# A change to a kernel

A Trainium2 kernel in raw Bass. Each change is traced through the code before it is run; then its result is given, and at the end why.

## The inputs

The reference program's inputs, by name, type and shape:

~~~text
x: float32 [16, 512, 256]
adj: float32 [16, 512, 512]
L0_gnn_W1: float32 [256, 256]
L0_gnn_b1: float32 [256]
L0_gnn_W2: float32 [256, 256]
L0_gnn_b2: float32 [256]
L0_gnn_W3: float32 [256, 256]
L0_gnn_b3: float32 [256]
L1_gnn_Wq: float32 [256, 256]
L1_gnn_bq: float32 [256]
L1_gnn_Wk: float32 [256, 256]
L1_gnn_bk: float32 [256]
L1_gnn_Wv: float32 [256, 256]
L1_gnn_bv: float32 [256]
L1_gnn_Wo: float32 [256, 256]
L1_gnn_bo: float32 [256]
~~~

## The kernel

This version passes the check below.

~~~python
from contextlib import ExitStack
import numpy as np
import concourse.bass as bass
from concourse import mybir
F32 = mybir.dt.float32
F32R = mybir.dt.float32r
ALU = mybir.AluOpType
ACT = mybir.ActivationFunctionType
P = 128
HEADS = 8
EPS = 1e-5
ADJ_T, AX, H1, S2, H2, S3, OUT3, X_T, K0, Q0, V, K1, Q1 = 0, 4, 6, 8, 10, 12, 14, 18, 20, 21, 22, 24, 25
JOBS = 26
JOB_BANKS = 3
BANK = [(j + (j >= X_T)) % JOB_BANKS for j in range(JOBS)]
PARTS = [2 if j in (AX, AX + 1, H2, H2 + 1) else 1 for j in range(JOBS)]
PLAN = {
    0: [(0, 0), (1, 0)], 1: [(2, 0), (3, 0)],
    2: [(AX, 0)], 3: [(AX, 1)], 5: [(AX + 1, 0)], 6: [(AX + 1, 1)],
    7: [(H1, 0)], 8: [(H1 + 1, 0)],
    10: [(S2, 0)], 11: [(S2 + 1, 0)],
    12: [(H2, 0)], 14: [(H2, 1)], 15: [(H2 + 1, 0)], 16: [(H2 + 1, 1)],
    18: [(S3, 0)], 19: [(S3 + 1, 0)],
    20: [(OUT3, 0)], 21: [(OUT3 + 1, 0)], 22: [(OUT3 + 2, 0)], 23: [(OUT3 + 3, 0)],
    25: [(X_T, 0), (X_T + 1, 0)],
    26: [(K0, 0)], 27: [(Q0, 0)], 28: [(V, 0)], 29: [(V + 1, 0)], 30: [(K1, 0)], 31: [(Q1, 0)],
}
assert [x for i in sorted(PLAN) for x in PLAN[i]] == [(j, k) for j in range(JOBS) for k in range(PARTS[j])]
RELU_JOBS = (H1, H1 + 1, H2, H2 + 1)
VECTOR_ONLY = (*range(OUT3, X_T), V, V + 1)
SCALAR_JOBS = [j for j in range(JOBS) if j not in VECTOR_ONLY]
EXP_LAG, TRANSPOSE_LAG = 1, 4
RINV_LAG, PV_LAG, CTX_LAG, WO_LAG, Y2_LAG, STATS2_LAG, NORM2_LAG = 6, 9, 9, 10, 11, 11, 12
NORM1_LAG = 1
SPLIT_X_SLOTS, LO_OF_X_SLOTS = (9, 13), (11, 14, 17, 18)
RESIDUAL_SLOTS, X_WITH_BIAS_SLOTS = (6, 10, 12, 15), (25, 26, 27, 29)
QKVO = ((1, 7, 12), (0, 10, 15), (2, 25, 26), (3, 25, 27))
GCN_SLOT, BIAS_SLOT = 1, 3
DRAIN_SLOTS = NORM2_LAG - 3
def gcn_attention_kernel(nc, x, adj, W1, b1, W2, b2, W3, b3, Wq, bq, Wk, bk, Wv, bv, Wo, bo, out):
    B, N, F = x.shape
    NT, FC = N // P, F // P
    DH = F // HEADS
    GROUP = P // DH
    GROUPS = HEADS // GROUP
    SLOTS = HEADS * NT
    STEPS = SLOTS // GROUP
    TERMS = P // DH
    assert (NT, FC, DH, GROUP, GROUPS, TERMS) == (4, 2, 32, 4, 2, 4)
    SCORE_SCALE = 2.0 * DH ** -0.5
    STACK_DMAS = 2 * TERMS
    MASKED = 4
    ACT_COPIES = 3
    x_v = x.rearrange("b (t p) f -> b p t f", p=P)
    adj_v = adj.rearrange("b (t p) m -> b p t m", p=P)
    out_v = out.rearrange("b (t p) f -> b p t f", p=P)
    with ExitStack() as ctx:
        def sb(name, shape, dt=F32):
            return ctx.enter_context(nc.sbuf_tensor(name, shape, dt))
        def sem(name):
            return ctx.enter_context(nc.semaphore(name))
        ident = sb("ident", [P, P])
        adj_in = sb("adj_in", [P, NT, N])
        mask = sb("mask", [P, NT, N])
        adjT = [sb(f"adjT_{k}", [P, NT, N], F32R) for k in "hl"]
        x_in = sb("x_in", [P, NT, F])
        xs = [sb(f"xs_{k}", [P, NT, F], F32R) for k in "hl"]
        xb = sb("xb", [P, NT, F])
        prod = [sb(f"prod_{k}", [P, NT * F], F32R) for k in "hl"]
        hid = sb("hid", [P, FC, N])
        hids = [sb(f"hids_{k}", [P, FC, N], F32R) for k in "hl"]
        y1 = sb("y1", [P, 2, 2, F])
        xn = sb("xn", [P, NT, F])
        res = sb("res", [P, NT, F])
        qk = {t: [sb(f"{t}_{k}", [P, GROUPS, N], F32R) for k in "hl"] for t in "qk"}
        stack = {t: sb(f"{t}_stack", [P, HEADS, N], F32R) for t in "qk"}
        v_new = sb("v_new", [P, NT, F])
        v_use = sb("v_use", [P, NT, F])
        masked = sb("masked", [P, MASKED, N])
        probs = sb("probs", [P, 4, N])
        probsT = sb("probsT", [P, 2, GROUP, N])
        ctxT = sb("ctxT", [P, GROUPS, NT, P])
        rinvT = sb("rinvT", [P, P])
        y2 = sb("y2", [P, 2, F])
        out_sb = sb("out_sb", [P, 2, F])
        w_gcn = [sb(f"w_gcn_{k}", [P, 3, FC, F], F32R) for k in "hl"]
        w_qkv = [sb(f"w_qkv_{k}", [P, 3, FC, F], F32R) for k in "hl"]
        w_o = sb("w_o", [P, FC, F])
        b_cols = sb("b_cols", [P, 4, FC])
        b_rows = sb("b_rows", [P, 3, F])
        rowmax = sb("rowmax", [P, GROUP])
        shift = sb("shift", [P, GROUP])
        rowsum = sb("rowsum", [P, 2, GROUP])
        rinv = sb("rinv", [P, 2, GROUP])
        rinv_wide = sb("rinv_wide", [P, P])
        stats1 = sb("stats1", [P, 2, 2, 6])
        mv1 = sb("mv1", [P, 2, 2, 2])
        ve1 = sb("ve1", [P, 2, 2])
        rstd1 = sb("rstd1", [P, 2, 2])
        stats2 = sb("stats2", [P, 2, 6])
        mv2 = sb("mv2", [P, 2, 2])
        ve2 = sb("ve2", [P, 2, 1])
        rstd2 = sb("rstd2", [P, 2, 1])
        minus_half = sb("minus_half", [P, 2])
        staged = probsT[:, :, :, :].rearrange("p a h n -> p (a h n)")[:, 0:7 * FC * F]\
            .rearrange("p (w c f) -> p w c f", w=7, c=FC)
        b_staged = masked[0:2 * FC, :, 0:P]
        b_by_feature = masked[0:2 * FC, 0, P:2 * P]
        def ps(name):
            return ctx.enter_context(nc.psum_tensor(name, [P, N], F32))
        score_ps = [ps("score0"), ps("score1")]
        turn_ps = [ps("turn0"), ps("turn1")]
        ctx_ps = ps("ctx_ps")
        ctx_acc, rinv_ps, wo_ps = ctx_ps[:, 0:P], ctx_ps[:, P:2 * P], ctx_ps[:, 2 * P:2 * P + F]
        job_ps = [ps(f"job{k}") for k in range(JOB_BANKS)]
        w_ps, b_ps = (score_ps[0], turn_ps[0], turn_ps[1], ctx_ps), score_ps[1]
        gcn_loaded, b_loaded, w_loaded = sem("gcn_loaded"), sem("b_loaded"), sem("w_loaded")
        ident_zero, ident_ready = sem("ident_zero"), sem("ident_ready")
        gcn_hi, gcn_ready = sem("gcn_hi"), sem("gcn_ready")
        b_ordered, b_turned, b_ready = sem("b_ordered"), sem("b_turned"), sem("b_ready")
        w_turned, w_hi, w_ready = sem("w_turned"), sem("w_hi"), sem("w_ready")
        x_loaded, adj_loaded = sem("x_loaded"), sem("adj_loaded")
        mask_loaded = [sem(f"mask_loaded{t}") for t in range(NT)]
        stack_ready = [sem(f"stack_ready{g}") for g in range(GROUPS)]
        v_ready = [sem(f"v_ready{g}") for g in range(GROUPS)]
        out_stored = [sem(f"out_stored{k}") for k in range(2)]
        x_hi, x_lo, xb_ready, res_ready = sem("x_hi"), sem("x_lo"), sem("xb_ready"), sem("res_ready")
        job_made, job_hi, job_done = sem("job_made"), sem("job_hi"), sem("job_done")
        hid_hi = sem("hid_hi")
        stats1_ready, mv1_ready = sem("stats1_ready"), sem("mv1_ready")
        ve1_ready, rstd1_ready, xn_ready = sem("ve1_ready"), sem("rstd1_ready"), sem("xn_ready")
        scores_made, masked_ready, shift_ready = sem("scores_made"), sem("masked_ready"), sem("shift_ready")
        probs_ready, turned = sem("probs_ready"), sem("turned")
        copied_act, copied_dve = sem("copied_act"), sem("copied_dve")
        rinv_raw, rinv_ready, pv_made, rinvT_ready, ctx_ready = (
            sem("rinv_raw"), sem("rinv_ready"), sem("pv_made"), sem("rinvT_ready"), sem("ctx_ready"))
        wo_made, y2_ready, stats2_ready, mv2_ready = (
            sem("wo_made"), sem("y2_ready"), sem("stats2_ready"), sem("mv2_ready"))
        ve2_ready, rstd2_ready, out_ready = sem("ve2_ready"), sem("rstd2_ready"), sem("out_ready")
        def exists(graph):
            b, off = graph
            return not isinstance(b, int) or 0 <= b + off < B
        def due(graph, per_graph, count):
            b, off = graph
            n = b * per_graph + (off * per_graph + count)
            return None if isinstance(n, int) and n <= 0 else n
        def held(eng, value):
            return eng.to_reg(value) if value is not None and not isinstance(value, int) else value
        def ago(b, slot, lag):
            return ((b, 0), slot - lag) if slot >= lag else ((b, -1), slot - lag + SLOTS)
        def iterations(eng, iteration, last_looped):
            iteration(-1)
            iteration(0)
            with eng.Fori(1, last_looped + 1) as b:
                iteration(b)
            for b in range(last_looped + 1, B):
                iteration(b)
            iteration(B)
        def starting(b):
            return isinstance(b, int) and b == -1
        def slots(b):
            return range(DRAIN_SLOTS if isinstance(b, int) and b == B else SLOTS)
        def jobs_in(slot):
            return [j for j, part in PLAN.get(slot, []) if part == PARTS[j] - 1]
        def last_in_bank(j):
            return max(k if k < j else k - JOBS for k in range(JOBS) if k != j and BANK[k] == BANK[j])
        def scalar_count(j):
            return sum(k <= j for k in SCALAR_JOBS)
        def act_copies(slot):
            return ACT_COPIES * (slot // GROUP) + min(slot % GROUP, ACT_COPIES)
        def split_target(j):
            if j < AX:
                return [t[:, j, :] for t in adjT]
            if j < H1:
                return [t[:, (j - AX) * N:(j - AX + 1) * N] for t in prod]
            if S2 <= j < H2:
                return [t[:, (j - S2) * N:(j - S2 + 1) * N] for t in prod]
            if S3 <= j < OUT3:
                return [t[:, (j - S3) * N:(j - S3 + 1) * N] for t in prod]
            if X_T <= j < K0:
                return [t[:, j - X_T, :] for t in hids]
            raise ValueError(j)
        block = ctx.enter_context(nc.Block())
        @block.sync
        def _(sp):
            sp.dma_start(x_in[:], x_v[0]).then_inc(x_loaded, 16)
            sp.dma_start(adj_in[:], adj_v[0]).then_inc(adj_loaded, 16)
            for n, w in enumerate((W1, W2, W3)):
                sp.dma_start(staged[:, n, :, :], w.rearrange("(c p) f -> p c f", p=P)).then_inc(gcn_loaded, 16)
            for n, v in enumerate((b1, b2, bq, bk)):
                sp.dma_start(b_staged[FC * (n % 2):FC * (n % 2 + 1), n // 2, :], v.rearrange("(c p) -> c p", p=P)).then_inc(b_loaded, 16)
            for n, v in enumerate((b3, bv, bo)):
                sp.dma_start(b_rows[:, n, :], v.partition_broadcast(P)).then_inc(b_loaded, 16)
            for n, w in enumerate((Wq, Wk, Wv, Wo)):
                sp.dma_start(staged[:, 3 + n, :, :], w.rearrange("(c p) f -> p c f", p=P)).then_inc(w_loaded, 16)
            def load_adj(b):
                if exists((b, 2)):
                    n = held(sp, due((b, 1), JOBS, ADJ_T + NT))
                    sp.wait_ge(ident_ready, 1)
                    sp.wait_ge(job_made, n)
                    sp.dma_start(adj_in[:], adj_v[b + 2]).then_inc(adj_loaded, 16)
            def load_x(b):
                if exists((b, 3)):
                    for used in (x_lo, xb_ready):
                        n = held(sp, due((b, 2), NT, NT))
                        sp.wait_ge(ident_ready, 1)
                        sp.wait_ge(used, n)
                    sp.dma_start(x_in[:], x_v[b + 3]).then_inc(x_loaded, 16)
            def load_mask(b, t):
                if exists((b, 1)):
                    if (n := held(sp, due((b, 0), SLOTS, SLOTS - (NT - 1 - t) * GROUP))) is not None:
                        sp.wait_ge(ident_ready, 1)
                        sp.wait_ge(masked_ready, n)
                    sp.dma_start(mask[:, t, :], adj_v[b + 1, :, t, :]).then_inc(mask_loaded[t], 16)
            def stack_group(b, g, t):
                if exists((b, 1)):
                    n = held(sp, due((b, 1), JOBS, {"k": (K0, K1), "q": (Q0, Q1)}[t][g] + 1))
                    sp.wait_ge(ident_ready, 1)
                    sp.wait_ge(job_done, n)
                    if (n := held(sp, due((b, 0), SLOTS, SLOTS // GROUPS * (g + 1)))) is not None:
                        sp.wait_ge(ident_ready, 1)
                        sp.wait_ge(scores_made, n)
                    for term in range(TERMS):
                        part = qk[t][term % 2 if t == "q" else term // 2]
                        sp.dma_start(
                            stack[t][DH * term:DH * (term + 1), GROUP * g:GROUP * (g + 1), :].bitcast(F32),
                            part[:, g, :].bitcast(F32)).then_inc(stack_ready[g], 16)
            def copy_v(b, g):
                if exists((b, 1)):
                    n = held(sp, due((b, 1), JOBS, V + 2))
                    sp.wait_ge(ident_ready, 1)
                    sp.wait_ge(job_done, n)
                    if (n := held(sp, due((b, 0), STEPS, NT * (g + 1)))) is not None:
                        sp.wait_ge(ident_ready, 1)
                        sp.wait_ge(pv_made, n)
                    cols = slice(g * P, (g + 1) * P)
                    sp.dma_start(v_use[:, :, cols], v_new[:, :, cols]).then_inc(v_ready[g], 16)
            def store(graph, t):
                if exists(graph):
                    b, off = graph
                    n = held(sp, due(graph, NT, t + 1))
                    sp.wait_ge(ident_ready, 1)
                    sp.wait_ge(out_ready, n)
                    sp.dma_start(out_v[b + off, :, t, :], out_sb[:, t % 2, :]).then_inc(out_stored[t % 2], 16)
            def iteration(b):
                load_mask_of_previous = not isinstance(b, int) or b >= 0
                if load_mask_of_previous:
                    stack_group(b - 1, 1, "k")
                    store((b, -1), 1)
                    stack_group(b - 1, 1, "q")
                    load_mask(b - 1, NT - 1)
                    store((b, -1), 2)
                load_adj(b)
                if load_mask_of_previous:
                    copy_v(b - 1, 1)
                    store((b, -1), 3)
                if isinstance(b, int) and b == B:
                    return
                load_mask(b, 0)
                load_mask(b, 1)
                stack_group(b, 0, "k")
                stack_group(b, 0, "q")
                load_mask(b, 2)
                store((b, 0), 0)
                copy_v(b, 0)
                load_x(b)
            load_x(-2)
            iterations(sp, iteration, B - 4)
            for k in range(2):
                n = held(sp, due((B - 1, 0), 16 * NT // 2, 16 * NT // 2))
                sp.wait_ge(ident_ready, 1)
                sp.wait_ge(out_stored[k], n)
        @block.tensor
        def _(pe):
            def three(dst, lhs, rhs, chunks, part=0, parts=1, sources=None):
                for c in range(chunks // parts * part, chunks // parts * (part + 1)):
                    if sources is not None:
                        graph, of_chunk = sources
                        pe.wait_ge(job_done, due(graph, JOBS, of_chunk[c] + 1))
                    for i, j in ((0, 0), (0, 1), (1, 0)):
                        last = pe.matmul(dst, lhs(i, c), rhs(j, c), start=(c == 0 and i + j == 0),
                                         stop=(c == chunks - 1 and i == 1))
                return last
            axT_part = [t[:].rearrange("p (c n) -> p c n", c=FC) for t in prod]
            sup_part = [t[:].rearrange("p (t f) -> p t f", t=NT) for t in prod]
            def turn_weights(n, w):
                pe.wait_ge(w_loaded, 16 * 4)
                for e in range(FC):
                    for c in range(FC):
                        last = pe.transpose(w_ps[n][:, (FC * e + c) * P:(FC * e + c + 1) * P],
                                            staged[:, 3 + w, c, e * P:(e + 1) * P], ident[:])
                last.then_inc(w_turned, 1)
            def turn_biases():
                pe.wait_ge(b_loaded, 16 * 7)
                pe.transpose(b_ps[:, 0:2 * FC], b_staged[:, 0, :], ident[0:2 * FC, 0:2 * FC])
                pe.wait_ge(b_ordered, 1)
                pe.transpose(b_ps[:, 2 * FC:4 * FC], b_by_feature,
                             ident[0:2 * FC, 0:2 * FC]).then_inc(b_turned, 1)
            def job(b, j, part):
                graph = (b, 1)
                if not exists(graph):
                    return
                bank = job_ps[BANK[j]]
                if part == 0 and (n := due(graph, JOBS, last_in_bank(j) + 1)) is not None:
                    pe.wait_ge(job_done, n)
                if j == ADJ_T:
                    pe.wait_ge(adj_loaded, due(graph, 16, 16))
                if starting(b):
                    for layer, first in enumerate((H1, S2, S3)):
                        if j == first:
                            pe.wait_ge(gcn_ready, layer + 1)
                    for n, first in enumerate((K0, Q0, V)):
                        if j == first:
                            pe.wait_ge(w_ready, FC * (n + 1))
                by_chunk = {AX: (0, 1, 2, 3), H1: (AX, AX + 1), S2: (H1, H1 + 1), H2: (S2, S2, S2 + 1, S2 + 1),
                            S3: (H2, H2 + 1), OUT3: (S3, S3, S3 + 1, S3 + 1), K0: (X_T, X_T + 1)}.get(j)
                sources = None if by_chunk is None else (graph, by_chunk)
                if j < AX:
                    for t in range(NT):
                        last = pe.transpose(bank[:, t * P:(t + 1) * P],
                                            adj_in[:, t, j * P:(j + 1) * P], ident[:])
                elif j < H1:
                    if j == AX and part == 0:
                        pe.wait_ge(x_hi, due(graph, 2, 2))
                        pe.wait_ge(x_lo, due(graph, NT, NT))
                    f = j - AX
                    last = three(bank[:], lambda i, m: xs[i][:, m, f * P:(f + 1) * P],
                                 lambda i, m: adjT[i][:, m, :], NT, part, PARTS[j], sources)
                elif j < S2:
                    f = j - H1
                    last = three(bank[:], lambda i, c: w_gcn[i][:, 0, c, f * P:(f + 1) * P],
                                 lambda i, c: axT_part[i][:, c, :], FC, sources=sources)
                elif j < H2 or S3 <= j < OUT3:
                    layer = 1 if j < H2 else 2
                    for t in range(2):
                        n = 2 * (j - (S2 if j < H2 else S3)) + t
                        last = three(bank[:, t * F:(t + 1) * F],
                                     lambda i, c: hids[i][:, c, n * P:(n + 1) * P],
                                     lambda i, c: w_gcn[i][:, layer, c, :], FC, sources=sources)
                elif j < S3:
                    f = j - H2
                    last = three(bank[:], lambda i, m: sup_part[i][:, m, f * P:(f + 1) * P],
                                 lambda i, m: adjT[i][:, m, :], NT, part, PARTS[j], sources)
                elif j < X_T:
                    n = j - OUT3
                    last = three(bank[:, 0:F],
                                 lambda i, m: adjT[i][:, m, n * P:(n + 1) * P],
                                 lambda i, m: sup_part[i][:, m, :], NT, sources=sources)
                elif j < K0:
                    for t in range(NT):
                        if j == X_T:
                            pe.wait_ge(xn_ready, due(graph, NT, t + 1))
                        last = pe.transpose(bank[:, t * P:(t + 1) * P],
                                            xn[:, t, (j - X_T) * P:(j - X_T + 1) * P], ident[:])
                elif j in (V, V + 1):
                    for t in range(2):
                        n = 2 * (j - V) + t
                        last = three(bank[:, t * F:(t + 1) * F],
                                     lambda i, c: hids[i][:, c, n * P:(n + 1) * P],
                                     lambda i, c: w_qkv[i][:, 2, c, :], FC)
                else:
                    g = 0 if j < V else 1
                    w = 0 if j in (Q0, Q1) else 1
                    last = three(bank[:], lambda i, c: w_qkv[i][:, w, c, g * P:(g + 1) * P],
                                 lambda i, c: hids[i][:, c, :], FC, sources=sources)
                if part == PARTS[j] - 1:
                    last.then_inc(job_made, 1)
            def scores(b, i):
                graph = (b, 0)
                if not exists(graph):
                    return
                step, h = divmod(i, GROUP)
                g, t = divmod(step, NT)
                if i % (SLOTS // GROUPS) == 0:
                    pe.wait_ge(stack_ready[g], due(graph, 16 * STACK_DMAS, 16 * STACK_DMAS))
                if (n := due(graph, SLOTS, i - 1)) is not None:
                    pe.wait_ge(masked_ready, n)
                head = GROUP * g + h
                pe.matmul(score_ps[i % 2][:], stack["q"][:, head, t * P:(t + 1) * P],
                          stack["k"][:, head, :], start=True, stop=True).then_inc(scores_made, 1)
            def turn(b, i):
                graph, k = ago(b, i, TRANSPOSE_LAG)
                if not exists(graph):
                    return
                pe.wait_ge(probs_ready, due(graph, SLOTS, k + 1))
                if (k - 2) % GROUP < ACT_COPIES:
                    if (n := due(graph, ACT_COPIES * STEPS, act_copies(k - 1))) is not None:
                        pe.wait_ge(copied_act, n)
                else:
                    if (n := due(graph, STEPS, (k - 1) // GROUP)) is not None:
                        pe.wait_ge(copied_dve, n)
                for c in range(NT):
                    last = pe.transpose(turn_ps[k % 2][:, c * P:(c + 1) * P],
                                        probs[:, k % 4, c * P:(c + 1) * P], ident[:])
                last.then_inc(turned, 1)
            def context(b, i):
                if (i - PV_LAG) % GROUP:
                    return
                graph, k = ago(b, i, PV_LAG)
                if not exists(graph):
                    return
                step = k // GROUP
                g, t = divmod(step, NT)
                pe.wait_ge(copied_act, due(graph, ACT_COPIES * STEPS, ACT_COPIES * (step + 1)))
                pe.wait_ge(copied_dve, due(graph, STEPS, step + 1))
                if t == 0:
                    pe.wait_ge(v_ready[g], due(graph, 16, 16))
                if (n := due(graph, STEPS, step)) is not None:
                    pe.wait_ge(ctx_ready, n)
                if (n := due(graph, NT, max(step - NT, 0))) is not None:
                    pe.wait_ge(y2_ready, n)
                for c in range(NT):
                    for h in range(GROUP):
                        col = g * P + DH * h
                        pe.matmul(ctx_acc[DH * h:DH * (h + 1), :], v_use[:, c, col:col + DH],
                                  probsT[:, step % 2, h, c * P:(c + 1) * P],
                                  start=(c == 0), stop=(c == NT - 1), tile_position=(0, DH * h))
                pe.wait_ge(rinv_ready, due(graph, STEPS, step + 1))
                pe.transpose(rinv_ps, rinv_wide[:], ident[:]).then_inc(pv_made, 1)
            def out_product(b, i):
                if (i - WO_LAG) % GROUP:
                    return
                graph, k = ago(b, i, WO_LAG)
                step = k // GROUP
                g, t = divmod(step, NT)
                if not exists(graph) or g != GROUPS - 1:
                    return
                pe.wait_ge(ctx_ready, due(graph, STEPS, step + 1))
                if isinstance(b, int) and b == 0:
                    pe.wait_ge(w_ready, 3 * FC + 1)
                for e in range(FC):
                    last = pe.matmul(wo_ps, ctxT[:, e, t, :], w_o[:, e, :], start=(e == 0), stop=(e == FC - 1))
                last.then_inc(wo_made, 1)
            def iteration(b):
                for i in slots(b):
                    if starting(b):
                        for n, (w, turn_slot, _) in enumerate(QKVO):
                            if i == turn_slot:
                                turn_weights(n, w)
                    scores(b, i)
                    turn(b, i)
                    context(b, i)
                    out_first = K0 in jobs_in(i)
                    if out_first:
                        out_product(b, i)
                    for j, part in PLAN.get(i, []):
                        job(b, j, part)
                    if not out_first:
                        out_product(b, i)
                    if starting(b) and i == BIAS_SLOT:
                        turn_biases()
            pe.wait_ge(ident_ready, 1)
            iterations(pe, iteration, B - 2)
        @block.scalar
        def _(act):
            def copy_turned(b, i):
                graph, k = ago(b, i, TRANSPOSE_LAG)
                step, h = divmod(k, GROUP)
                if not exists(graph) or h >= ACT_COPIES:
                    return
                act.wait_ge(turned, due(graph, SLOTS, k + 1))
                if (n := due(graph, STEPS, step - 1)) is not None:
                    act.wait_ge(pv_made, n)
                act.activation(probsT[:, step % 2, h, :], turn_ps[k % 2][:], ACT.Copy).then_inc(copied_act, 1)
            def exponentials(b, i):
                graph, k = ago(b, i, EXP_LAG)
                if not exists(graph):
                    return
                step, h = divmod(k, GROUP)
                act.wait_ge(shift_ready, due(graph, SLOTS, k + 1))
                if (n := due(graph, SLOTS, k - 3)) is not None:
                    act.wait_ge(turned, n)
                if h == 0 and (n := due(graph, STEPS, step - 1)) is not None:
                    act.wait_ge(rinv_raw, n)
                act.activation(probs[:, k % 4, :], masked[:, k % MASKED, :], ACT.Exp, bias=shift[:, h:h + 1],
                               scale=SCORE_SCALE, accum_out=rowsum[:, step % 2, h:h + 1]).then_inc(probs_ready, 1)
            def job(b, j):
                graph = (b, 1)
                if not exists(graph) or j in VECTOR_ONLY:
                    return
                bank = job_ps[BANK[j]][:]
                act.wait_ge(job_made, due(graph, JOBS, j + 1))
                if starting(b) and j == H1:
                    act.wait_ge(b_ready, 1)
                if j in RELU_JOBS:
                    layer, f = (0, j - H1) if j < S2 else (1, j - H2)
                    if (n := due(graph, JOBS, S2 if layer else H2 + 2 - JOBS)) is not None:
                        act.wait_ge(job_done, n)
                    act.activation(hid[:, f, :], bank, ACT.Relu, bias=b_cols[:, layer, f:f + 1]).then_inc(job_hi, 1)
                elif j in (K0, Q0, K1, Q1):
                    g = 0 if j < V else 1
                    t = "q" if j in (Q0, Q1) else "k"
                    if (n := due(graph, 16 * STACK_DMAS, 0)) is not None:
                        act.wait_ge(stack_ready[g], n)
                    act.activation(qk[t][0][:, g, :], bank, ACT.Identity,
                                   bias=b_cols[:, 2 + (t == "k"), g:g + 1]).then_inc(job_hi, 1)
                else:
                    act.activation(split_target(j)[0], bank, ACT.Copy).then_inc(job_hi, 1)
            def split_x(b, k):
                graph = (b, 2)
                if exists(graph):
                    act.wait_ge(x_loaded, due(graph, 16, 16))
                    if (n := due((b, 1), JOBS, AX + 2)) is not None:
                        act.wait_ge(job_made, n)
                    half = slice(2 * k, 2 * k + 2)
                    act.activation(xs[0][:, half, :], x_in[:, half, :], ACT.Copy).then_inc(x_hi, 1)
            def iteration(b):
                for i in slots(b):
                    copy_turned(b, i)
                    exponentials(b, i)
                    if i in SPLIT_X_SLOTS:
                        split_x(b, SPLIT_X_SLOTS.index(i))
                    for j in jobs_in(i):
                        job(b, j)
                    if starting(b) and i == GCN_SLOT:
                        act.wait_ge(gcn_loaded, 16 * 3)
                        for layer in range(3):
                            act.activation(w_gcn[0][:, layer, :, :], staged[:, layer, :, :],
                                           ACT.Copy).then_inc(gcn_hi, 1)
            for k in range(2):
                split_x(-2, k)
            iterations(act, iteration, B - 3)
        @block.vector
        def _(dve):
            def split_weights(n, w):
                turned_w = w_ps[n][:].rearrange("p (e f) -> p e f", e=FC)
                dve.wait_ge(w_turned, n + 1)
                if w == 3:
                    dve.tensor_copy(w_o[:], turned_w).then_inc(w_ready, 1)
                    return
                for e in range(FC):
                    order = "p (g h d) -> p g d h" if w < 2 else "p (g h d) -> p g h d"
                    hi, lo = (w_qkv[i][:, w, e, :].rearrange("p (g a b) -> p g a b", g=GROUPS,
                                                             a=DH if w < 2 else GROUP) for i in range(2))
                    src = turned_w[:, e, :].rearrange(order, g=GROUPS, h=GROUP)
                    dve.tensor_copy(hi, src).then_inc(w_hi, 1)
                    dve.wait_ge(w_hi, FC * n + e + 1)
                    dve.tensor_tensor(lo, src, hi.bitcast(F32), ALU.subtract).then_inc(w_ready, 1)
            def order_biases():
                dve.wait_ge(b_loaded, 16 * 7)
                dve.tensor_copy(b_by_feature.rearrange("n (d h) -> n d h", h=GROUP),
                                b_staged[:, 1, :].rearrange("n (h d) -> n d h", h=GROUP)).then_inc(b_ordered, 1)
            def keep_biases():
                dve.wait_ge(b_turned, 1)
                dve.tensor_copy(b_cols[:].rearrange("p n c -> p (n c)"), b_ps[:, 0:4 * FC]).then_inc(b_ready, 1)
            def mask_scores(b, i):
                graph = (b, 0)
                if not exists(graph):
                    return
                t = i // GROUP % NT
                made = held(dve, due(graph, SLOTS, i + 1))
                used = held(dve, due(graph, SLOTS, i + 1 - MASKED))
                loaded = held(dve, due(graph, 16, 16))
                dve.wait_ge(ident_ready, 1)
                dve.wait_ge(scores_made, made)
                if used is not None:
                    dve.wait_ge(probs_ready, used)
                if i % GROUP == 0 and i < SLOTS // GROUPS:
                    dve.wait_ge(mask_loaded[t], loaded)
                dve.tensor_tensor_reduce(masked[:, i % MASKED, :], score_ps[i % 2][:], mask[:, t, :], 1.0,
                                         float(np.finfo(np.float32).min), ALU.mult, ALU.max,
                                         rowmax[:, i % GROUP:i % GROUP + 1]).then_inc(masked_ready, 1)
            def copy_turned(b, i):
                graph, k = ago(b, i, TRANSPOSE_LAG)
                step, h = divmod(k, GROUP)
                if not exists(graph) or h < ACT_COPIES:
                    return
                dve.wait_ge(turned, due(graph, SLOTS, k + 1))
                if (n := due(graph, STEPS, step - 1)) is not None:
                    dve.wait_ge(pv_made, n)
                dve.tensor_copy(probsT[:, step % 2, h, :], turn_ps[k % 2][:]).then_inc(copied_dve, 1)
            def reciprocals(b, i):
                if (i - RINV_LAG) % GROUP:
                    return
                graph, k = ago(b, i, RINV_LAG)
                if not exists(graph):
                    return
                step = k // GROUP
                dve.wait_ge(probs_ready, due(graph, SLOTS, GROUP * (step + 1)))
                dve.reciprocal(rinv[:, step % 2, :], rowsum[:, step % 2, :]).then_inc(rinv_raw, 1)
            def widen_reciprocals(b, i):
                if (i - RINV_LAG) % GROUP:
                    return
                graph, k = ago(b, i, RINV_LAG)
                if not exists(graph):
                    return
                step = k // GROUP
                dve.wait_ge(rinv_raw, due(graph, STEPS, step + 1))
                if (n := due(graph, STEPS, step)) is not None:
                    dve.wait_ge(pv_made, n)
                dve.tensor_copy(rinv_wide[:].rearrange("p (h d) -> p h d", h=GROUP),
                                rinv[:, step % 2, :].unsqueeze(2).to_broadcast([P, GROUP, DH]))\
                    .then_inc(rinv_ready, 1)
            def copy_reciprocals(b, i):
                if (i - CTX_LAG) % GROUP:
                    return
                graph, k = ago(b, i, CTX_LAG)
                if not exists(graph):
                    return
                step = k // GROUP
                g, t = divmod(step, NT)
                dve.wait_ge(pv_made, due(graph, STEPS, step + 1))
                dve.tensor_copy(rinvT[:], rinv_ps).then_inc(rinvT_ready, 1)
            def normalise_context(b, i):
                if (i - CTX_LAG) % GROUP:
                    return
                graph, k = ago(b, i, CTX_LAG)
                if not exists(graph):
                    return
                step = k // GROUP
                g, t = divmod(step, NT)
                dve.wait_ge(rinvT_ready, due(graph, STEPS, step + 1))
                dve.tensor_tensor(ctxT[:, g, t, :], ctx_acc, rinvT[:], ALU.mult).then_inc(ctx_ready, 1)
            def residual2(b, i):
                if (i - Y2_LAG) % GROUP:
                    return
                graph, k = ago(b, i, Y2_LAG)
                g, t = divmod(k // GROUP, NT)
                if not exists(graph) or g != GROUPS - 1:
                    return
                dve.wait_ge(wo_made, due(graph, NT, t + 1))
                dve.wait_ge(res_ready, due(graph, NT, NT))
                dve.tensor_tensor(y2[:, t % 2, :], wo_ps, res[:, t, :], ALU.add).then_inc(y2_ready, 1)
            def moments2(b, i):
                if (i - STATS2_LAG) % GROUP:
                    return
                graph, k = ago(b, i, STATS2_LAG)
                g, t = divmod(k // GROUP, NT)
                if not exists(graph) or g != GROUPS - 1:
                    return
                dve.wait_ge(y2_ready, due(graph, NT, t + 1))
                dve.bn_stats(stats2[:, t % 2, :], y2[:, t % 2, :]).then_inc(stats2_ready, 1)
            def variance2(b, i):
                if (i - STATS2_LAG) % GROUP:
                    return
                graph, k = ago(b, i, STATS2_LAG)
                g, t = divmod(k // GROUP, NT)
                if not exists(graph) or g != GROUPS - 1:
                    return
                n = held(dve, due(graph, NT, t + 1))
                dve.wait_ge(ident_ready, 1)
                dve.wait_ge(stats2_ready, n)
                dve.bn_aggr(mv2[:, t % 2, :], stats2[:, t % 2, :]).then_inc(mv2_ready, 1)
            def normalise2(b, i):
                if (i - NORM2_LAG) % GROUP:
                    return
                graph, k = ago(b, i, NORM2_LAG)
                g, t = divmod(k // GROUP, NT)
                if not exists(graph) or g != GROUPS - 1:
                    return
                dve.wait_ge(rstd2_ready, due(graph, NT, t + 1))
                if (n := due(graph, 16 * NT // 2, 16 * (t // 2))) is not None:
                    dve.wait_ge(out_stored[t % 2], n)
                dve.tensor_scalar(out_sb[:, t % 2, :], y2[:, t % 2, :], mv2[:, t % 2, 0:1], rstd2[:, t % 2, 0:1],
                                  ALU.subtract, ALU.mult).then_inc(out_ready, 1)
            def job(b, j):
                graph = (b, 1)
                if not exists(graph):
                    return
                bank = job_ps[BANK[j]][:]
                if j in VECTOR_ONLY:
                    dve.wait_ge(job_made, due(graph, JOBS, j + 1))
                else:
                    dve.wait_ge(job_hi, due(graph, len(SCALAR_JOBS), scalar_count(j)))
                if j in RELU_JOBS:
                    f = j - (H1 if j < S2 else H2)
                    order = (H1, H1 + 1, H2, H2 + 1).index(j)
                    dve.tensor_copy(hids[0][:, f, :], hid[:, f, :]).then_inc(hid_hi, 1)
                    dve.wait_ge(hid_hi, due(graph, len(RELU_JOBS), order + 1))
                    dve.tensor_tensor(hids[1][:, f, :], hid[:, f, :], hids[0][:, f, :].bitcast(F32),
                                      ALU.subtract).then_inc(job_done, 1)
                elif j in (K0, Q0, K1, Q1):
                    g = 0 if j < V else 1
                    t = "q" if j in (Q0, Q1) else "k"
                    dve.scalar_tensor_tensor(out=qk[t][1][:, g, :], in0=bank,
                                             scalar=b_cols[:, 2 + (t == "k"), g:g + 1],
                                             in1=qk[t][0][:, g, :].bitcast(F32),
                                             op0=ALU.add, op1=ALU.subtract).then_inc(job_done, 1)
                elif j in (V, V + 1):
                    for g in range(GROUPS):
                        if (n := due(graph, 16, 0)) is not None:
                            dve.wait_ge(v_ready[g], n)
                    n = 2 * (j - V)
                    dve.tensor_tensor(v_new[:, n:n + 2, :], bank.rearrange("p (t f) -> p t f", t=2),
                                      b_rows[:, 1:2, :].to_broadcast([P, 2, F]), ALU.add).then_inc(job_done, 1)
                else:
                    hi, lo = split_target(j)
                    dve.tensor_tensor(lo, bank, hi.bitcast(F32), ALU.subtract).then_inc(job_done, 1)
            def residual1(b, t):
                graph = (b, 1)
                if not exists(graph):
                    return
                a, k = divmod(t, 2)
                dve.wait_ge(job_made, due(graph, JOBS, OUT3 + t + 1))
                dve.wait_ge(xb_ready, due(graph, NT, t + 1))
                dve.tensor_tensor(y1[:, a, k, :], job_ps[BANK[OUT3 + t]][:, 0:F], xb[:, t, :],
                                  ALU.add).then_inc(job_done, 1)
            def moments1(b, t):
                graph = (b, 1)
                if not exists(graph):
                    return
                a, k = divmod(t, 2)
                dve.wait_ge(job_done, due(graph, JOBS, OUT3 + t + 1))
                dve.bn_stats(stats1[:, a, k, :], y1[:, a, k, :]).then_inc(stats1_ready, 1)
            def variance1(b, t):
                graph = (b, 1)
                if not exists(graph):
                    return
                a, k = divmod(t, 2)
                n = held(dve, due(graph, NT, t + 1))
                dve.wait_ge(ident_ready, 1)
                dve.wait_ge(stats1_ready, n)
                dve.bn_aggr(mv1[:, a, k, :], stats1[:, a, k, :]).then_inc(mv1_ready, 1)
            def normalise1(b, a):
                graph = (b, 1)
                if not exists(graph):
                    return
                dve.wait_ge(rstd1_ready, due(graph, 2, a + 1))
                if (n := due(graph, NT, 0)) is not None:
                    dve.wait_ge(res_ready, n)
                for t in range(2):
                    dve.tensor_scalar(xn[:, 2 * a + t, :], y1[:, a, t, :], mv1[:, a, t, 0:1],
                                      rstd1[:, a, t:t + 1], ALU.subtract, ALU.mult).then_inc(xn_ready, 1)
            def iteration(b):
                for i in slots(b):
                    outs = [j - OUT3 for j in jobs_in(i) if OUT3 <= j < X_T]
                    mask_scores(b, i)
                    if OUT3 + 3 in jobs_in(i - NORM1_LAG):
                        for a in range(2):
                            normalise1(b, a)
                    reciprocals(b, i)
                    copy_reciprocals(b, i)
                    copy_turned(b, i)
                    for t in outs:
                        residual1(b, t)
                    widen_reciprocals(b, i)
                    normalise_context(b, i)
                    for t in outs:
                        moments1(b, t)
                    residual2(b, i)
                    for j in jobs_in(i):
                        if not OUT3 <= j < X_T:
                            job(b, j)
                    moments2(b, i)
                    for t in outs:
                        variance1(b, t)
                    normalise2(b, i)
                    variance2(b, i)
                    if starting(b):
                        for n, (w, _, split_slot) in enumerate(QKVO):
                            if i == split_slot:
                                split_weights(n, w)
                        if i == BIAS_SLOT - 1:
                            order_biases()
                        if i == BIAS_SLOT:
                            keep_biases()
            iterations(dve, iteration, B - 2)
        @block.gpsimd
        def _(pool):
            pool.memset(ident[:], 0.0).then_inc(ident_zero, 1)
            pool.memset(minus_half[:], -0.5).then_inc(ident_zero, 1)
            pool.wait_ge(ident_zero, 2)
            pool.affine_select(out=ident[:], in_=ident[:], compare_op=ALU.not_equal, fill=1.0, base=0,
                               pattern=[[-1, P]], channel_multiplier=1).then_inc(ident_ready, 1)
            def shifts(b, i):
                graph = (b, 0)
                if exists(graph):
                    h = i % GROUP
                    n = held(pool, due(graph, SLOTS, i + 1))
                    pool.wait_ge(ident_ready, 1)
                    pool.wait_ge(masked_ready, n)
                    pool.tensor_scalar(shift[:, h:h + 1], rowmax[:, h:h + 1], -SCORE_SCALE, None,
                                       ALU.mult).then_inc(shift_ready, 1)
            def lo_of_x(b, t):
                graph = (b, 2)
                if exists(graph):
                    pool.wait_ge(x_hi, due(graph, 2, t // 2 + 1))
                    pool.tensor_tensor(xs[1][:, t, :], x_in[:, t, :], xs[0][:, t, :].bitcast(F32),
                                       ALU.subtract).then_inc(x_lo, 1)
            def x_with_bias(b, t):
                graph = (b, 2)
                if exists(graph):
                    if (n := due((b, 1), JOBS, X_T)) is not None:
                        pool.wait_ge(job_done, n)
                    pool.tensor_tensor(xb[:, t, :], x_in[:, t, :], b_rows[:, 0, :], ALU.add).then_inc(xb_ready, 1)
            def residual(b, t):
                graph = (b, 0)
                if exists(graph):
                    pool.wait_ge(xn_ready, due(graph, NT, NT))
                    if (n := due(graph, NT, 0)) is not None:
                        pool.wait_ge(y2_ready, n)
                    pool.tensor_tensor(res[:, t, :], xn[:, t, :], b_rows[:, 2, :], ALU.add).then_inc(res_ready, 1)
            def rstd_1(b, a):
                graph = (b, 1)
                if exists(graph):
                    n = held(pool, due(graph, NT, 2 * a + 2))
                    pool.wait_ge(ident_ready, 1)
                    pool.wait_ge(mv1_ready, n)
                    pool.tensor_scalar(ve1[:, a, :], mv1[:, a, :, 1], EPS, None, ALU.add).then_inc(ve1_ready, 1)
                    pool.wait_ge(ve1_ready, due(graph, 2, a + 1))
                    pool.tensor_tensor(rstd1[:, a, :], ve1[:, a, :], minus_half[:], ALU.pow).then_inc(rstd1_ready, 1)
            def rstd_2(b, i):
                if (i - STATS2_LAG) % GROUP:
                    return
                graph, k = ago(b, i, STATS2_LAG)
                g, t = divmod(k // GROUP, NT)
                if not exists(graph) or g != GROUPS - 1:
                    return
                n = held(pool, due(graph, NT, t + 1))
                pool.wait_ge(ident_ready, 1)
                pool.wait_ge(mv2_ready, n)
                pool.tensor_scalar(ve2[:, t % 2, :], mv2[:, t % 2, 1:2], EPS, None, ALU.add).then_inc(ve2_ready, 1)
                pool.wait_ge(ve2_ready, due(graph, NT, t + 1))
                pool.tensor_tensor(rstd2[:, t % 2, :], ve2[:, t % 2, :], minus_half[:, 0:1],
                                   ALU.pow).then_inc(rstd2_ready, 1)
            def iteration(b):
                for i in slots(b):
                    shifts(b, i)
                    rstd_2(b, i)
                    if i in LO_OF_X_SLOTS:
                        lo_of_x(b, LO_OF_X_SLOTS.index(i))
                    if i in X_WITH_BIAS_SLOTS:
                        x_with_bias(b, X_WITH_BIAS_SLOTS.index(i))
                    if i in RESIDUAL_SLOTS:
                        residual(b, RESIDUAL_SLOTS.index(i))
                    for a in range(2):
                        if OUT3 + 2 * a + 1 in jobs_in(i):
                            rstd_1(b, a)
            for t in range(NT):
                lo_of_x(-2, t)
            for layer in range(3):
                pool.wait_ge(gcn_hi, layer + 1)
                pool.tensor_tensor(w_gcn[1][:, layer, :, :], staged[:, layer, :, :],
                                   w_gcn[0][:, layer, :, :].bitcast(F32), ALU.subtract).then_inc(gcn_ready, 1)
            pool.wait_ge(b_loaded, 16 * 7)
            for t in range(NT):
                x_with_bias(-2, t)
            iterations(pool, iteration, B - 3)
_INS = ["x", "adj", "L0_gnn_W1", "L0_gnn_b1", "L0_gnn_W2", "L0_gnn_b2", "L0_gnn_W3", "L0_gnn_b3",
        "L1_gnn_Wq", "L1_gnn_bq", "L1_gnn_Wk", "L1_gnn_bk", "L1_gnn_Wv", "L1_gnn_bv", "L1_gnn_Wo", "L1_gnn_bo"]
def kernel(**inputs):
    import concourse.bacc as _bacc
    from concourse.bass_utils import run_bass_kernel_spmd as _run
    nc = _bacc.Bacc("TRN2", target_bir_lowering=False, num_devices=1)
    arrays, args = {}, []
    for name in _INS:
        a = np.ascontiguousarray(inputs[name])
        arrays[f"in_{name}"] = a
        args.append(nc.dram_tensor(f"in_{name}", a.shape, mybir.dt.from_np(a.dtype), kind="ExternalInput").ap())
    out = nc.dram_tensor("out", inputs["x"].shape, F32, kind="ExternalOutput").ap()
    gcn_attention_kernel(nc, *args, out)
    r = _run(nc, [arrays], core_ids=[0])
    return r.results[0]["out"]
~~~

## The check

Each version is built for the chip and then run in the instruction-level simulator with its race detector on. The run must end, and the outputs must be finite and agree with the reference within bounds. A version can fail by a data race, a semaphore race, a deadlock, NaN or inf, wrong values, a read of memory that it has not written, or a refusal by the build. The simulator fills memory that was never written with NaN and refuses most reads of bytes that still belong to an earlier tile.

## Change 1, to the kernel above

~~~diff
--- before.py
+++ after.py
@@ -50,7 +50,7 @@
     SCORE_SCALE = 2.0 * DH ** -0.5
     STACK_DMAS = 2 * TERMS
     MASKED = 4
-    ACT_COPIES = 3
+    ACT_COPIES = 2
     x_v = x.rearrange("b (t p) f -> b p t f", p=P)
     adj_v = adj.rearrange("b (t p) m -> b p t m", p=P)
     out_v = out.rearrange("b (t p) f -> b p t f", p=P)
~~~

### Trace

1. The diff has one hunk: `ACT_COPIES` goes from 3 to 2. It reaches `act_copies(slot)`, the branch in PE `turn`, the `copied_act` wait in `context`, and the h tests in both `copy_turned` functions. The places touched are `turn_ps[0/1]`, `probsT[:, step % 2, h, :]`, `copied_act` and `copied_dve`. No shape or allocation changes.

2. Who copies what? ACT returns for `h >= ACT_COPIES`, so it copies h = 0, 1. DVE returns for `h < ACT_COPIES`, so it copies h = 2, 3. Together they cover every k once. The h = 2 copy on DVE is `tensor_copy` from PSUM to SBUF in fp32, which VectorE may do. Operands are legal.

3. Does the `copied_act` count still match? There are two increments per step, and `context` waits `due(graph, ACT_COPIES * STEPS, ACT_COPIES * (step + 1))`: 2 at step 0, 16 at step 7. For `turn`, k=2 needs copy 0: act_copies(1) = 1. k=3 needs copy 1: act_copies(2) = 2. k=6 needs copy 4: act_copies(5) = 2+1 = 3. k=31 has (29)%4=1, and act_copies(30) = 14+2 = 16, the last ACT copy. This side scales with the constant.

4. Does the `copied_dve` count match? `.then_inc(copied_dve, 1)` now runs twice per step, giving 2*STEPS = 16 per graph. The waits still use `due(graph, STEPS, (k - 1) // GROUP)` and `due(graph, STEPS, step + 1)`, one per step and 8 per graph. At graph 0 step 0 `context` wants 1 where 2 copies are needed; at step 7 it wants 8 where 16 are needed. For graph 1 step 0 it wants 9, already exceeded by graph 0's 16. The waits become too weak, and increasingly so.

5. First trip in detail, b=0, PE slot 8: k=4 reuses `turn_ps[0]`, last read by DVE for k=2 at slot 6. (k-2)%4 = 2, so the else branch runs with (3)//4 = 0, and `due` gives None: no wait. Does something else order it? PE slot 7 runs job H1=6 with sources AX, AX+1, so it waits `job_done` >= 6 for that graph. The DVE increments it in its slot 6 job, after `copy_turned(b, 6)`. The Trainium skill's PSUM page calls the VectorE queue strict FIFO, and this completion follows the copy. That one place is probably covered by accident, so it is not the fault to rest on.

6. PE slot 9: k=5 writes `turn_ps[1]`, whose previous content k=3 is read by DVE at slot 7. (5-2)%4 = 3, so the wait is `copied_dve` >= 4//4 = 1. The k=2 copy alone supplies 1; the k=3 copy is the second. Other PE waits: `scores(0, 9)` waits `masked_ready` >= 8, from DVE `mask_scores(b, 7)`, which is issued before `copy_turned(b, 7)`. `probs_ready` >= 6 comes from ACT slot 6. Slot 8 job H1+1=7 waits `job_done` for sources 4 and 5 and for bank 1's job 4, all at or before DVE slot 6. None follows the k=3 copy. The transpose can overwrite the bank while VectorE reads it.

7. `context` in the same slot 9: it reads `probsT[:, 0, 3, :]`, the destination of the k=3 copy, after `copied_act` >= 2 and `copied_dve` >= 1. `v_ready` follows sync DMAs tied to `job_done` of the previous iteration. `rinv_ready` is waited only after the PV matmuls. So that read is unordered against the DVE write too.

8. Middle trip, slot 12: k=8 needs copy 6 (DVE slot 10), the third DVE copy, but waits 7//4 = 1. Job 8 at PE slot 10 waits `job_done` >= 8, from DVE slot 8; job 9 at slot 11 waits bank 0's job 6. `masked_ready` >= 11 precedes the slot 10 copy on DVE. The coverage seen in step 5 does not recur here, so this is also open.

9. Could anything hang or make an ambiguous semaphore? All `copied_dve` increments come from one in-order queue and every threshold is reached early, so no wait starves. The probsT reuse waits on `pv_made`, one per step, are unchanged and consistent.

10. Weighing: the unscaled `copied_dve` thresholds leave PE transposes unordered with VectorE reads of the same PSUM bank from slot 9 of graph 0, and PV matmuls unordered with the h = 3 copy. The PSUM page also says such same-bank access by two engines is an error rather than arbitrated. Stale or NaN values could follow, but the missing order exists on every schedule and is met first. The forecast is a data race on `turn_ps[1]` or `probsT`.

Verdict before the run: it fails with a data race (chance of passing: 2 in 100).

### Result

The version failed with a data race.

~~~text
PsumBankConflict: PSUM bank conflict (core 0): PE WRITE(turn1) and the earlier DVE READ(turn1) both use PSUM bank 3, partitions 0-31, and nothing orders them: the earlier instruction is DVE instruction #83 and engine PE is only synchronized with DVE instructions through #82.
Prior Instruction I-4082 : DVE TensorCopy wait:S[turned]>=4 out=[dt.float32@probsT_set+1536:[[4096, 128], [1, 512]]] in=[dt.float32@turn1_set:[[512, 128], [1, 512]]]  update:S[copied_dve]++1
Current Instruction I-955 :  PE Matmult wait:S[copied_dve]>=1 out=[dt.float32@turn1_set:[[512, 128], [1, 128]]] in=[dt.float32@ident_set:[[128, 128], [1, 128]], dt.float32@probs_set+512:[[2048, 128], [1, 128]]] start_tensor_calc=True stop_tensor_calc=True is_transpose=True tile_size=(128, 128) tile_position=(0, 0) 
~~~

## Trying a fix

Steps 4 and 6 hold: PE's `copied_dve` >= 1 before writing `turn1` admits the k = 2 copy, #82, not #83, the k = 3 copy that waits `turned` >= 4. Both `copied_dve` waits need counts scaled by `GROUP - ACT_COPIES`, with `turn` counting each copy individually.

~~~diff
--- before.py
+++ after.py
@@ -388,5 +388,5 @@
                         pe.wait_ge(copied_act, n)
                 else:
-                    if (n := due(graph, STEPS, (k - 1) // GROUP)) is not None:
+                    if (n := due(graph, (GROUP - ACT_COPIES) * STEPS, k - 1 - act_copies(k - 1))) is not None:
                         pe.wait_ge(copied_dve, n)
                 for c in range(NT):
@@ -403,5 +403,5 @@
                 g, t = divmod(step, NT)
                 pe.wait_ge(copied_act, due(graph, ACT_COPIES * STEPS, ACT_COPIES * (step + 1)))
-                pe.wait_ge(copied_dve, due(graph, STEPS, step + 1))
+                pe.wait_ge(copied_dve, due(graph, (GROUP - ACT_COPIES) * STEPS, (GROUP - ACT_COPIES) * (step + 1)))
                 if t == 0:
                     pe.wait_ge(v_ready[g], due(graph, 16, 16))
~~~

`turn` now waits for 1 at k = 4 and 2 at k = 5; in graph 1, k = 0 and k = 1 wait for 15 and 16. `context` waits for 2 after step 0 and 16 after step 7. Every awaited copy sits in an earlier slot, so no deadlock should arise. The remaining risk is new register expressions on PE, or an ordering lost with the moved h = 2 copy; its `turned` and `pv_made` waits appear sufficient. Chance of passing: 93 in 100.

The patched version passed the check.

The pass confirms the two patched waits together; no run tested `context`'s alone, and the patched version was not run on a chip. The patch cures the fault, adds no order beyond the needed copies and gives up nothing. "the k = 2 copy, #82" is false: `mask_scores(0, 7)` comes directly before the k = 3 copy. "Steps 4 and 6 hold" is too wide: job 7 waits only for bank 1's job 4.

## Why change 1 failed

Where nothing else orders the two, a wait before a bank is reused must reach the count of the last reader of the bank, and a wait before `probsT` is read must reach the count of its last writer, a rule that comes from the code. Before the change VectorE copied only h = 3, so `(k - 1) // GROUP` and `step + 1` were the exact ordinals. The PSUM page says that a TensorE write and a VectorE read in one bank and quadrant at the same time are not arbitrated, raise `PSUM_COLLISION` and give mostly wrong reads, so on a chip the changed kernel could end with that error and wrong values (not run).

The trace in hindsight. The forecast was right, by the reported cause. Step 6 decided it, with the very pair in the message.

Step 6 also holds a false statement: "Slot 8 job H1+1=7 waits `job_done` for sources 4 and 5". `by_chunk` has no key 7, so `.get(j)` gives None and job 7 waits only for bank 1's job 4. The finding stands, since even less orders the pair.

The message does not show the `probsT` fault of step 7 or the k=8 case of step 8; both follow from the code, not run separately. The patched version has neither: `context` waits for 2 copies per step, and k=8 waits for 7 - `act_copies(7)` = 3, the k=6 copy.

To carry over. When a change moves work between two engines that each increment a semaphore per item, recount the increments per step on both and see that each wait reaches the ordinal of the last earlier read or write that it has to cover, unless another wait already orders it. Check the side whose thresholds do not use the changed constant first.
